# A change to a kernel

A Trainium2 kernel in raw Bass. Each change is traced through the code before it is run; then its result is given, and at the end why.

## The inputs

From the reference program:

~~~python
kernel_name = 'mk_recurrent_d1_jaxref_r8_604d7a'
~~~

The reference program's inputs, by name, type and shape:

~~~text
L0_attn_x: float32 [4, 1024, 128]
L0_attn_ln1_w: float32 [6, 128]
L0_attn_ln1_b: float32 [6, 128]
L0_attn_wq: float32 [6, 128, 128]
L0_attn_wk: float32 [6, 128, 128]
L0_attn_wv: float32 [6, 128, 128]
L0_attn_wo: float32 [6, 128, 128]
L0_attn_bo: float32 [6, 128]
L0_attn_ln2_w: float32 [6, 128]
L0_attn_ln2_b: float32 [6, 128]
L0_attn_w1: float32 [6, 128, 512]
L0_attn_w2: float32 [6, 512, 128]
L0_ffn_router_w: float32 [8, 128]
L0_ffn_router_b: float32 [8]
L0_ffn_expert_w: float32 [8, 128, 128]
L0_ffn_expert_b: float32 [8, 128]
~~~

## The kernel

This version passes the check below. Parts that the changes do not touch are left out, as marked.

~~~python
from contextlib import ExitStack
import concourse.bass as bass
from concourse import mybir
ALU = mybir.AluOpType
ACT = mybir.ActivationFunctionType
AX_X = mybir.AxisListType.X
F32 = mybir.dt.float32
F32R = mybir.dt.float32r
I32 = mybir.dt.int32
EPS = 1e-5
SLOPE = 0.01
def build_program(nc, x_in, ln_params, wq, wk, wv, wo, bo, w1, w2, router_wT, router_b, expert_wT, expert_b, out):
    NBATCH, T, D = x_in.shape
    L = wq.shape[0]
    FF = w1.shape[2]
    E = router_wT.shape[1]
    H = 8
    DH = D // H
    P = 128
    NT = T // P
    HALF = T // 2
    NC = FF // P
    NF = 2 * NC
    assert NBATCH == 4 and D == P and NT == 8 and NC == 4 and E == 8
    with ExitStack() as ctx:
        def sb(name, shape, dt=F32):
            return ctx.enter_context(nc.sbuf_tensor(name, shape, dt))
# ... lines 28 to 31 left out
        psT = ps("psT", [P, T])
        psM = ps("psM", [P, T])
# ... lines 34 to 42 stand in the diff
        wv_all = sb("wv_all", [P, L, D])
        wo_all = sb("wo_all", [P, L, D])
        w1_all = sb("w1_all", [P, L, FF])
        w2_all = sb("w2_all", [P, L, NC, D])
# ... lines 47 to 53 left out
        ident = sb("ident", [P, P])
# ... lines 55 to 64 left out
        rstd = sb("rstd", [P, 2, NT])
        shift = sb("shift", [P, 2, NT])
        xh1 = sb("xh1", [P, 2, T])
        xnT = sb("xnT", [P, T])
# ... lines 69 to 86 left out
        xn2_hi = sb("xn2_hi", [P, T], F32R)
        xn2_lo = sb("xn2_lo", [P, T], F32R)
        hsl = sb("hsl", [P, 2, HALF])
        hid = sb("hid", [P, NC, HALF])
        ewn = sb("ewn", [P, E, D])
        ew_hi = sb("ew_hi", [P, E, D], F32R)
        ew_lo = sb("ew_lo", [P, E, D], F32R)
        rwT = sb("rwT", [P, E])
        rb_bc = sb("rb_bc", [P, E])
        eb_diag = sb("eb_diag", [NT * E, NT, D])
        lg = sb("lg", [P, NT, E])
# ... lines 98 to 122 stand in the diff
                S[name] = sem(name)
            return S[name]
        def wait(eng, name, value):
            if isinstance(value, int) and value <= 0:
                return
            eng.wait_ge(sig(name), value)
        def tile(a, t):
            return a[:, t * P:(t + 1) * P]
# ... lines 131 to 134 left out
        def xb(a, b, lo=0, n=T):
            if isinstance(b, int):
                return a[:, b, lo:lo + n]
            return a[:, :, :].rearrange("p b t -> p (b t)")[:, bass.ds(b * T + lo, n)]
        def of_layer(a, l, lo, n):
# ... lines 140 to 142 left out
            if isinstance(l, int):
                return flat[:, l * w + lo:l * w + lo + n]
            return flat[:, bass.ds(l * w + lo, n)]
        def param(k, l):
# ... lines 147 to 157 stand in the diff
            with eng.Fori(1, L) as l:
# ... lines 159 to 174 left out
        def _(sp):
            sp.dma_start(xraw[:, 0, :], x_in[0].rearrange("(p t) d -> p (t d)", p=P)) \
                .then_inc(sig("x_first_loaded"), 16)
            sp.dma_start(ewn[:, :, :], expert_wT).then_inc(sig("expert_loaded"), 16)
# ... lines 179 to 184 stand in the diff
                sp.dma_start(wv_all[:, l, :], wv[l]).then_inc(sig("attn_loaded"), 16)
                sp.dma_start(wo_all[:, l, :], wo[l]).then_inc(sig("attn_loaded"), 16)
                sp.dma_start(w1_all[:, l, :], w1[l]).then_inc(sig("ffn_loaded"), 16)
                sp.dma_start(w2_all[:, l, :, :], w2[l].rearrange("(p c) d -> p c d", c=NC)) \
                    .then_inc(sig("ffn_loaded"), 16)
            for b in range(NBATCH):
                sp.wait_ge(sig("out_ready"), b + 1)
                sp.dma_start(out[b].rearrange("(p t) d -> p (t d)", p=P), xraw[:, b, :]) \
                    .then_inc(sig("stored"), 16)
            sp.wait_ge(sig("stored"), 16 * NBATCH)
        @block.tensor
        def _(pe):
            def transposes(dst, src):
                for t in range(NT):
                    last = nc.tensor.transpose(tile(dst, t), tile(src, t), ident[:, :])
                return last
            def split_product(dst, hi_w, lo_w, hi_x, lo_x):
                nc.tensor.matmul(dst, hi_w, hi_x, start=True, stop=False)
# ... lines 203 to 216 stand in the diff
                pe.wait_ge(sig("pickT_ready"), b + 1)
                wait(pe, "bias_added", 2 * b + half)
                for t in range(4):
# ... lines 220 to 256 stand in the diff
                cols = slice(half * HALF, (half + 1) * HALF)
                split_product(psH[:, i % 2, :], w1_hi[:, c, :], w1_lo[:, c, :], xn2_hi[:, cols], xn2_lo[:, cols]) \
                    .then_inc(sig("h_done"), 1)
# ... lines 260 to 265 stand in the diff
                    last = nc.tensor.matmul(tile(psY, t), tile(hid[:, i % NC, :], t), of_layer(w2_all, l, c * D, D),
                                            start=(c == 0 and t == 0), stop=(c == NC - 1), skip_group_check=True)
                if c == NC - 1:
                    last.then_inc(sig("y_done"), 1)
            def slot(l, j):
# ... lines 271 to 273 left out
                def ffn_step(i):
                    if ffn:
                        if i < NF:
                            if i == 0 and j == 2:
                                pe.wait_ge(sig("w1_staged"), l + 1)
# ... lines 279 to 284 stand in the diff
                    pe.wait_ge(sig("xnT_ready"), n + 1)
                    if j == 0:
                        pe.wait_ge(sig("wkv_staged"), l + 1)
                    for h in (0, 1):
                        last = nc.tensor.matmul(psT[:, h * HALF:(h + 1) * HALF], wk_s[:, :],
                                                xnT[:, h * HALF:(h + 1) * HALF], start=True, stop=True)
                    last.then_inc(sig("k_done"), 1)
                    wait(pe, "x1_added", n)
                    for t in range(NT):
                        last = nc.tensor.matmul(tile(psM, t), tile(xnT, t), of_layer(wq_all, l, 0, D),
                                                start=True, stop=True)
                    last.then_inc(sig("q_done"), 1)
# ... lines 297 to 301 left out
                if attn:
                    pe.wait_ge(sig("expk_ready"), n + 1)
                    transposes(psT, expk).then_inc(sig("tk_done"), 1)
# ... lines 305 to 311 left out
                if attn:
# ... lines 313 to 315 left out
                    for t in range(NT):
                        last = nc.tensor.matmul(psS[:, 0:D], tile(xh1[:, j % 2, :], t), tile(expkT, t),
# ... lines 318 to 325 left out
                if attn:
# ... lines 327 to 330 left out
                    transposes(psT, qsm).then_inc(sig("tq_done"), 1)
                ffn_step(7)
                if norm2:
# ... lines 334 to 336 left out
                    transposes(psT, xh2).then_inc(sig("t2_done"), 1)
                if attn:
# ... lines 339 to 341 left out
                    for t in range(NT):
                        last = nc.tensor.matmul(tile(psM, t), tile(qsmT, t), mix[:, :], start=True, stop=True)
                    last.then_inc(sig("attn_done"), 1)
                ffn_step(8)
                if norm1_next(l, j):
                    pe.wait_ge(sig("xh1a_ready"), 4 * (n + 2))
                    pe.wait_ge(sig("xh1b_ready"), n + 2)
                    pe.wait_ge(sig("qsmT_ready"), n + 1)
                    wait(pe, "xn2_ready", n)
                    transposes(psT, xh1[:, (j + 1) % 2, :]).then_inc(sig("t1_done"), 1)
                ffn_step(9)
            pe.wait_ge(sig("ffn_loaded"), 16 * 2 * L)
# ... lines 354 to 362 stand in the diff
            slots(pe, slot)
        @block.scalar
        def _(act):
            act.dma_start(rwT[:, :], router_wT).then_inc(sig("router_loaded"), 16)
            act.dma_start(rb_bc[:, :], router_b.rearrange("(a e) -> a e", a=1).broadcast_to([P, E])) \
                .then_inc(sig("router_loaded"), 16)
# ... lines 369 to 412 stand in the diff
                .then_inc(sig("ew_hi_ready"), 1)
# ... lines 414 to 420 stand in the diff
                    last = nc.scalar.activation(gate[:, b, :], gate[:, b, :], ACT.Silu)
                last.then_inc(sig("gate_ready"), 1)
            def slot(l, j):
                (attn, _), (norm2, lm), (ffn, _) = items(l, j)
                n = 4 * l + j
                f = n - 2
                def slope(i):
                    if ffn:
# ... lines 429 to 439 stand in the diff
                        wait(act, "t2_done", n - 1)
                    dst = xh1[:, (j + 1) % 2, :] if norm == 0 else xh2
                    batch = (j + 1) % 4 if norm == 0 else (j - 1) % 4
                    for t in tiles:
                        nc.scalar.activation(tile(dst, t), xb(X, batch, t * P, P), ACT.Identity,
                                             bias=shift[:, norm, t:t + 1], scale=rstd[:, norm, t:t + 1]) \
                            .then_inc(sig(("xh1a_ready", "xh2_ready")[norm]), 1)
# ... lines 447 to 461 left out
                if attn:
                    act.wait_ge(sig("tk_done"), n + 1)
                    nc.scalar.activation(expkT[:, :], psT[:, :], ACT.Copy).then_inc(sig("expkT_ready"), 1)
# ... lines 465 to 474 left out
                if attn:
                    act.wait_ge(sig("tq_done"), n + 1)
                    nc.scalar.activation(qsmT[:, :], psT[:, :], ACT.Copy).then_inc(sig("qsmT_ready"), 1)
                slope(7)
                if norm2:
                    act.wait_ge(sig("t2_done"), n)
                    wait(act, "xn2_lo_ready", 2 * (n - 1))
                    if j == 1:
# ... lines 483 to 497 stand in the diff
            def tile_statistics(norm, name, src, tiles=range(NT)):
                for t in tiles:
                    last = nc.vector.bn_stats(st[:, norm, t, :], src(t))
                last.then_inc(sig(name + "_st"), 1)
            def token_statistics(norm, name, st_count, count):
                dve.wait_ge(sig(name + "_st"), st_count)
                nc.vector.tensor_tensor(negmean[:, norm, :], st[:, norm, :, 1], st[:, norm, :, 4], ALU.add)
                nc.vector.tensor_tensor(sdiff[:, norm, :], st[:, norm, :, 1], st[:, norm, :, 4], ALU.subtract)
                nc.vector.tensor_tensor(sdev[:, norm, :], st[:, norm, :, 2], st[:, norm, :, 5], ALU.add) \
                    .then_inc(sig(name + "_sum"), 1)
                dve.wait_ge(sig(name + "_sum"), count)
                nc.vector.tensor_tensor(sdiff[:, norm, :], sdiff[:, norm, :], sdiff[:, norm, :], ALU.mult)
                nc.vector.tensor_scalar(negmean[:, norm, :], negmean[:, norm, :], -0.5, None, ALU.mult)
                nc.vector.tensor_scalar(sdev[:, norm, :], sdev[:, norm, :], 1.0 / D, EPS, ALU.mult, ALU.add) \
                    .then_inc(sig(name + "_sq"), 1)
                dve.wait_ge(sig(name + "_sq"), count)
# ... lines 514 to 530 stand in the diff
                nc.vector.tensor_tensor(lg[:, :, :], psS[:, 0:NT * E].rearrange("p (t e) -> p t e", e=E),
                                        rb_bc[:, :].unsqueeze(1).broadcast_to([P, NT, E]), ALU.add) \
                    .then_inc(sig("lg_ready"), 1)
                dve.wait_ge(sig("lg_ready"), b + 1)
                nc.vector.tensor_reduce(lmax[:, :], lg[:, :, :], AX_X, ALU.max).then_inc(sig("lmax_ready"), 1)
                dve.wait_ge(sig("lmax_ready"), b + 1)
                nc.vector.tensor_tensor(eq[:, :, :], lg[:, :, :],
                                        lmax[:, :].unsqueeze(2).broadcast_to([P, NT, E]), ALU.is_equal) \
                    .then_inc(sig("eq_ready"), 1)
                nc.vector.tensor_tensor(lg[:, :, :], lg[:, :, :],
                                        lmax[:, :].unsqueeze(2).broadcast_to([P, NT, E]), ALU.subtract) \
                    .then_inc(sig("lsub_ready"), 1)
                dve.wait_ge(sig("eq_ready"), b + 1)
                nc.vector.tensor_tensor(eq[:, :, :], eq[:, :, :],
                                        rank[:, :].unsqueeze(1).broadcast_to([P, NT, E]), ALU.mult) \
                    .then_inc(sig("score_ready"), 1)
                dve.wait_ge(sig("score_ready"), b + 1)
                nc.vector.tensor_reduce(lmax2[:, :], eq[:, :, :], AX_X, ALU.max).then_inc(sig("lmax2_ready"), 1)
                dve.wait_ge(sig("lmax2_ready"), b + 1)
                nc.vector.tensor_tensor(eq[:, :, :], eq[:, :, :],
                                        lmax2[:, :].unsqueeze(2).broadcast_to([P, NT, E]), ALU.is_equal) \
                    .then_inc(sig("first_ready"), 1)
            def pick_weight(b):
                dve.wait_ge(sig("lexp_ready"), b + 1)
                nc.vector.tensor_reduce(lsum[:, :], le[:, :, :], AX_X, ALU.add).then_inc(sig("lsum_ready"), 1)
                dve.wait_ge(sig("lsum_ready"), b + 1)
# ... lines 557 to 611 stand in the diff
            input_variances(0)
            dve.wait_ge(sig("x_loaded"), 16 * (NBATCH - 1))
            input_statistics(1, 0)
# ... lines 615 to 624 left out
            dve.wait_ge(sig("rank_ready"), E)
# ... lines 626 to 646 stand in the diff
                f = n - 2
                par = j % 2
                fbatch = (j - 2) % 4
                nbatch = (j - 1) % 4
                def leaky(i):
                    if ffn:
# ... lines 653 to 658 stand in the diff
                    wait(dve, "xnT_ready", n)
# ... lines 660 to 662 left out
                    nc.vector.tensor_copy(wv_s[:, :], of_layer(wv_all, l, 0, D)).then_inc(sig("wkv_staged"), 1)
# ... lines 664 to 667 left out
                if ffn:
                    dve.wait_ge(sig("xn2_ready"), f + 1)
                    wait(dve, "h_done", NF * f)
                    nc.vector.tensor_copy(xn2_hi[:, :], xn2[:, :]).then_inc(sig("xn2_hi_ready"), 1)
# ... lines 672 to 695 left out
                if attn:
# ... lines 697 to 704 left out
                    if j == 0:
                        dve.wait_ge(sig("bias_done"), l + 1)
                        nc.vector.tensor_copy(bias_row[:, :], psS[:, 0:D]).then_inc(sig("bias_ready"), 1)
                if norm1_next(l, j):
                    wait(dve, "y_added", 2 * (n - 3) + 2)
# ... lines 710 to 717 stand in the diff
                        .then_inc(sig("qsum_ready"), 1)
                leaky(4)
                if attn:
                    dve.wait_ge(sig("qsum_ready"), n + 1)
                    nc.vector.reciprocal(qrec[:, :], qsum[:, :]).then_inc(sig("qrec_ready"), 1)
                    nc.vector.reciprocal(krec[:, :], ksum[:, par:par + 1]).then_inc(sig("krec_ready"), 1)
                    dve.wait_ge(sig("g_done"), n + 1)
# ... lines 725 to 734 left out
                if attn:
                    dve.wait_ge(sig("mix_done"), n + 1)
                    dve.wait_ge(sig("krec_ready"), n + 1)
                    nc.vector.scalar_tensor_tensor(mix[:, :], psS[:, 0:D], krec[:, 0:1], bias_row[:, :],
                                                   ALU.mult, ALU.add).then_inc(sig("mix_ready"), 1)
                if norm1_next(l, j):
                    normalise_rest(n + 1, (j + 1) % 4, (j + 1) % 2)
                leaky(7)
# ... lines 743 to 748 stand in the diff
                        nc.vector.tensor_copy(w1_hi[:, :, :],
# ... lines 750 to 752 left out
            dve.wait_ge(sig("attn_loaded"), 16 * 4 * L)
# ... lines 754 to 762 stand in the diff
            for b in range(NBATCH):
                if b == NBATCH - 1:
# ... lines 765 to 768 left out
        def _(pool):
# ... lines 770 to 781 stand in the diff
                .then_inc(sig("mask_step"), 1)
# ... lines 783 to 786 left out
            for e in range(E):
                nc.gpsimd.memset(rank[:, e:e + 1], float(E - e)).then_inc(sig("rank_ready"), 1)
            def reciprocal_deviations(norm, name, count):
                pool.wait_ge(sig(name + "_var"), count)
                nc.gpsimd.tensor_tensor(rstd[:, norm, :], veps[:, norm, :], minus_half[:, :], ALU.pow) \
                    .then_inc(sig(name + "_rstd"), 1)
# ... lines 793 to 820 stand in the diff
                        cols = slice(h * HALF, (h + 1) * HALF)
                        nc.gpsimd.tensor_tensor(xn2_lo[:, cols], xn2[:, cols], xn2_hi[:, cols].bitcast(F32),
                                                ALU.subtract).then_inc(sig("xn2_lo_ready"), 1)
# ... lines 824 to 847 stand in the diff
                nc.gpsimd.tensor_tensor(xraw[:, b, :], xraw[:, b, :], gate[:, b, :], ALU.add) \
# ... lines 849 to 877 left out
~~~

## The check

Each version is built for the chip and then run in the instruction-level simulator with its race detector on. The run must end, and the outputs must be finite and agree with the reference within bounds. A version can fail by a data race, a semaphore race, a deadlock, NaN or inf, wrong values, a read of memory that it has not written, or a refusal by the build. The simulator fills memory that was never written with NaN and refuses most reads of bytes that still belong to an earlier tile.

## Change 1, to the kernel above

~~~diff
--- before.py
+++ after.py
@@ -34,9 +34,8 @@
         psY = ps("psY", [P, HALF])
         psS = ps("psS", [P, HALF])
         psH = ps("psH", [P, 2, HALF])
-        tokens = sb("tokens", [P, 2 * NBATCH, T])
-        xraw = tokens[:, 0:NBATCH, :]
-        X = tokens[:, NBATCH:, :]
+        xraw = sb("xraw", [P, NBATCH, T])
+        X = sb("X", [P, NBATCH, T])
         gate = sb("gate", [P, NBATCH, T])
         wq_all = sb("wq_all", [P, L, D])
         wk_all = sb("wk_all", [P, L, D])
@@ -98,25 +97,29 @@
         lmax = sb("lmax", [P, NT])
         eq = sb("eq", [P, NT, E])
         lmax2 = sb("lmax2", [P, NT])
-        pick = sb("pick", [P, NT, E])
+        pick = sb("pick", [P, 2, NT, E])
         le = sb("le", [P, NT, E])
         lsum = sb("lsum", [P, NT])
         lrec = sb("lrec", [P, NT])
         pickT = sb("pickT", [NT * E, P])
         NBUF = 4
         ebuf = sb("ebuf", [P, NBUF, E, D])
-        ACT_PRODUCT = (0, 1, 2, 3, 4, 5, 6, 7)
         DVE_SUM = (3, 7)
-        def act_products(t):
-            return sum(u < t for u in ACT_PRODUCT)
-        def dve_products(t):
-            return 2 * t - act_products(t)
-        def dve_sums(t):
-            return sum(u < t for u in DVE_SUM)
-        def pool_sums(t):
-            return t - dve_sums(t)
-        def through(upto, b, t):
-            return upto(NT) * b + upto(t + 1) if t >= 0 else upto(NT) * (b - 1) + upto(NT + t + 1)
+        def expert_tokens(b):
+            return xnT[:, :] if b < 2 else hid[:, 2 * b - 4:2 * b - 2, :].rearrange("p c t -> p (c t)")
+        def expert_bank(b, t, half):
+            if b < 2 and t % 2 == 0:
+                return psM[:, half * HALF:(half + 1) * HALF]
+            return psH[:, half, :]
+        def dve_sums(b, t):
+            return len(DVE_SUM) * b + sum(u <= t for u in DVE_SUM)
+        def pool_sums(b, t):
+            return NT * b + t + 1 - dve_sums(b, t)
+        def summed_before(b, t):
+            b, t = (b, t - NBUF) if t >= NBUF else (b - 1, t - NBUF + NT)
+            return dve_sums(b, t) if t in DVE_SUM else pool_sums(b, t)
+        def in_slot(b):
+            return 0 if b < NBATCH - 1 else 1
         S = {}
         def sig(name):
             if name not in S:
@@ -147,11 +150,6 @@
             if isinstance(l, int):
                 return lnp[:, k, l:l + 1]
             return lnp[:, k, bass.ds(l, 1)]
-        def batches(eng, body):
-            body(0, True)
-            with eng.Fori(1, NBATCH - 1) as b:
-                body(b, True)
-            body(NBATCH - 1, False)
         def slots(eng, slot):
             for j in range(4):
                 slot(0, j)
@@ -179,6 +177,9 @@
             for b in range(1, NBATCH):
                 sp.dma_start(xraw[:, b, :], x_in[b].rearrange("(p t) d -> p (t d)", p=P)) \
                     .then_inc(sig("x_loaded"), 16)
+            sp.wait_ge(sig("eb_zeroed"), 1)
+            for t in range(NT):
+                sp.dma_start(eb_diag[E * t:E * (t + 1), t, :], expert_b).then_inc(sig("eb_loaded"), 16)
             for l in range(L):
                 sp.dma_start(wk_all[:, l, :], wk[l]).then_inc(sig("attn_loaded"), 16)
                 sp.dma_start(wq_all[:, l, :], wq[l]).then_inc(sig("attn_loaded"), 16)
@@ -203,14 +204,16 @@
                 nc.tensor.matmul(dst, lo_w, hi_x, start=False, stop=False)
                 return nc.tensor.matmul(dst, hi_w, lo_x, start=False, stop=True)
             def normalised_tiles(b):
-                pe.wait_ge(sig("const_ready"), 5)
+                pe.wait_ge(sig("const_ready"), 4)
                 pe.wait_ge(sig("xh0_ready"), b + 1)
-                transposes(psT, xh1[:, 0, :]).then_inc(sig("t0_done"), 1)
+                wait(pe, "xn0T_ready", b)
+                transposes(psT, xh1[:, in_slot(b), :]).then_inc(sig("t0_done"), 1)
             def logits(b):
                 pe.wait_ge(sig("router_loaded"), 32)
                 pe.wait_ge(sig("xn0T_ready"), b + 1)
+                wait(pe, "lg_ready", b)
                 for t in range(NT):
-                    last = nc.tensor.matmul(psS[:, t * E:(t + 1) * E], tile(xnT, t), rwT[:, :],
+                    last = nc.tensor.matmul(psS[:, t * E:(t + 1) * E], tile(expert_tokens(b), t), rwT[:, :],
                                             start=True, stop=True)
                 last.then_inc(sig("logits_done"), 1)
             def picked_bias(b, half):
@@ -220,37 +223,40 @@
                     last = nc.tensor.matmul(tile(psY, t), pickT[:, :], eb_diag[:, 4 * half + t, :],
                                             start=True, stop=True)
                 last.then_inc(sig("ebias_done"), 1)
-            def expert_batch(b, more):
-                for t in range(NT):
-                    if t % 4 == 0:
-                        pe.wait_ge(sig("xn0_lo_ready"), 2 * b + t // 4 + 1)
-                    bank = (psM[:, :], psH[:, :, :].rearrange("p a b -> p (a b)"))[t % 2]
-                    wait(pe, "picked_dve", through(dve_products, b, t - 2))
-                    wait(pe, "picked_act", through(act_products, b, t - 2))
-                    for h in range(2):
-                        split_product(bank[:, h * HALF:(h + 1) * HALF], tile(xn2_hi, t), tile(xn2_lo, t),
-                                      ew_hi[:, 4 * h:4 * h + 4, :], ew_lo[:, 4 * h:4 * h + 4, :]) \
-                            .then_inc(sig("experts_done"), 1)
-                    if t in (1, 3) and not (isinstance(b, int) and b == 0):
-                        picked_bias(b - 1, t // 2)
-                    if t == 3 and more:
-                        normalised_tiles(b + 1)
-                    if t == 5 and more:
-                        logits(b + 1)
-                    if t == 5:
-                        pe.wait_ge(sig("const_ready"), 5)
-                        wait(pe, "bias_added", 2 * b)
-                        nc.tensor.transpose(psY[0:NT * E, 0:P], pick[:, :, :].rearrange("p t e -> p (t e)"),
-                                            ident[:, :]).then_inc(sig("pickT_done"), 1)
+            def expert_step(b, t):
+                if t % 4 == 0:
+                    pe.wait_ge(sig("xn0_lo_ready"), 2 * b + t // 4 + 1)
+                before = t - 1 if b >= 2 else t - 2
+                for h, picked in enumerate(("picked_dve", "picked_act")):
+                    wait(pe, picked, NT * b + before + 1)
+                    split_product(expert_bank(b, t, h), tile(xn2_hi, t), tile(xn2_lo, t),
+                                  ew_hi[:, 4 * h:4 * h + 4, :], ew_lo[:, 4 * h:4 * h + 4, :]) \
+                        .then_inc(sig("experts_done"), 1)
+                if t in (1, 3) and b > 0:
+                    picked_bias(b - 1, t // 2)
+                if t == 5:
+                    pe.wait_ge(sig("const_ready"), 4)
+                    wait(pe, "bias_added", 2 * b)
+                    nc.tensor.transpose(psY[0:NT * E, 0:P], pick[:, b % 2, :, :].rearrange("p t e -> p (t e)"),
+                                        ident[:, :]).then_inc(sig("pickT_done"), 1)
             normalised_tiles(0)
             logits(0)
             pe.wait_ge(sig("ew_split"), 1)
             pe.wait_ge(sig("eb_loaded"), 16 * NT)
-            batches(pe, expert_batch)
-            for half in range(2):
-                picked_bias(NBATCH - 1, half)
+            for b in range(2):
+                for t in range(NT):
+                    expert_step(b, t)
+                    if t == 3:
+                        normalised_tiles(b + 1)
+                    if t == 5:
+                        logits(b + 1)
+                    if t == 6 and b == 1:
+                        normalised_tiles(3)
+            logits(3)
             def w1_step(f, i):
                 half, c = i // NC, i % NC
+                if isinstance(f, int) and f == 0 and i < 2:
+                    pe.wait_ge(sig(("picked_dve", "picked_act")[i]), NT * NBATCH)
                 if c == 0:
                     pe.wait_ge(sig("xn2_lo_ready"), 2 * f + half + 1)
                 wait(pe, "hid_ready", NF * f + i - 1)
@@ -260,6 +266,8 @@
             def w2_step(f, l, i):
                 c = i % NC
                 pe.wait_ge(sig("hid_ready"), NF * f + i + 1)
+                if isinstance(f, int) and f == 0 and i == 0:
+                    pe.wait_ge(sig("bias_added"), 2 * NBATCH)
                 if c == 0:
                     wait(pe, "y_added", 2 * f + i // NC)
                 for t in range(4):
@@ -279,6 +287,10 @@
                             w1_step(f, i)
                         if i >= 2:
                             w2_step(f, lf, i - 2)
+                    elif attn and i < NT:
+                        expert_step(n + 2, i)
+                    elif attn and n == 1:
+                        picked_bias(NBATCH - 1, i - NT)
                 ffn_step(0)
                 ffn_step(1)
                 if attn:
@@ -354,9 +366,8 @@
             pe.wait_ge(sig("attn_loaded"), 16 * 4 * L)
             pe.wait_ge(sig("param_loaded"), 16 * 2)
             pe.wait_ge(sig("ones_ready"), 1)
-            pe.wait_ge(sig("picked_dve"), NBATCH * dve_products(NT))
-            pe.wait_ge(sig("picked_act"), NBATCH * act_products(NT))
-            pe.wait_ge(sig("bias_added"), 2 * NBATCH)
+            pe.wait_ge(sig("lg_ready"), NBATCH)
+            pe.wait_ge(sig("xn0T_ready"), NBATCH)
             pe.wait_ge(sig("xh1a_ready"), 4)
             pe.wait_ge(sig("xh1b_ready"), 1)
             transposes(psT, xh1[:, 0, :]).then_inc(sig("t1_done"), 1)
@@ -369,44 +380,38 @@
             act.dma_start(lnp[:, :, :], ln_params).then_inc(sig("param_loaded"), 16)
             act.dma_start(bo_row[:, :, :], bo.rearrange("l (a d) -> a l d", a=1)).then_inc(sig("param_loaded"), 16)
             def normalise_input(b, tiles):
+                k = in_slot(b)
                 if tiles.start == 0:
-                    act.wait_ge(sig("ln1_shift"), b + 1)
-                    wait(act, "t0_done", b)
-                    wait(act, "x0_ready", b)
+                    act.wait_ge(sig("in_shift"), b + 1)
+                    if k == 0:
+                        wait(act, "t0_done", b)
+                        wait(act, "x0_ready", b)
                 for t in tiles:
-                    last = nc.scalar.activation(tile(xh1[:, 0, :], t), xb(xraw, b, t * P, P), ACT.Identity,
-                                                bias=shift[:, 0, t:t + 1], scale=rstd[:, 0, t:t + 1])
+                    last = nc.scalar.activation(tile(xh1[:, k, :], t), xb(xraw, b, t * P, P), ACT.Identity,
+                                                bias=shift[:, k, t:t + 1], scale=rstd[:, k, t:t + 1])
                 if tiles.stop == NT:
                     last.then_inc(sig("xh0_ready"), 1)
             def residual_stream(b):
                 act.wait_ge(sig("xh0_ready"), b + 1)
-                nc.scalar.activation(xb(X, b), xh1[:, 0, :], ACT.Copy).then_inc(sig("x0_ready"), 1)
+                nc.scalar.activation(xb(X, b), xh1[:, in_slot(b), :], ACT.Copy).then_inc(sig("x0_ready"), 1)
             def feature_major(b):
                 act.wait_ge(sig("t0_done"), b + 1)
-                wait(act, "xn0_lo_ready", 2 * b)
-                nc.scalar.activation(xnT[:, :], psT[:, :], ACT.Copy).then_inc(sig("xn0T_ready"), 1)
+                if b < 2:
+                    wait(act, "xn0_lo_ready", 2 * b)
+                nc.scalar.activation(expert_tokens(b), psT[:, :], ACT.Copy).then_inc(sig("xn0T_ready"), 1)
             def router_exponentials(b):
                 act.wait_ge(sig("lsub_ready"), b + 1)
                 nc.scalar.activation(le[:, :, :], lg[:, :, :], ACT.Exp).then_inc(sig("lexp_ready"), 1)
-            def expert_batch(b, more):
-                for t in range(NT):
-                    if t in ACT_PRODUCT:
-                        act.wait_ge(sig("experts_done"), 2 * NT * b + 2 * t + 2)
-                        act.wait_ge(sig("pick_ready"), b + 1)
-                        wait(act, "dve_summed", through(dve_sums, b, t - NBUF))
-                        wait(act, "pool_summed", through(pool_sums, b, t - NBUF))
-                        bank = (psM[:, HALF:], psH[:, 1, :])[t % 2]
-                        for e in range(4):
-                            last = nc.scalar.activation(ebuf[:, t % NBUF, 4 + e, :], tile(bank, e), ACT.Copy,
-                                                        scale=pick[:, t, 4 + e:5 + e])
-                        last.then_inc(sig("picked_act"), 1)
-                    if more and t < 3:
-                        normalise_input(b + 1, range(3 * t, min(3 * t + 3, NT)))
-                    if more and t == 4:
-                        feature_major(b + 1)
-                        residual_stream(b + 1)
-                    if more and t == 6:
-                        router_exponentials(b + 1)
+            def expert_step(b, t):
+                act.wait_ge(sig("experts_done"), 2 * NT * b + 2 * t + 2)
+                act.wait_ge(sig("pick_ready"), b + 1)
+                if NT * b + t >= NBUF:
+                    act.wait_ge(sig("dve_summed" if (t - NBUF) % NT in DVE_SUM else "pool_summed"),
+                                summed_before(b, t))
+                for e in range(4):
+                    last = nc.scalar.activation(ebuf[:, t % NBUF, 4 + e, :], tile(expert_bank(b, t, 1), e), ACT.Copy,
+                                                scale=pick[:, b % 2, t, 4 + e:5 + e])
+                last.then_inc(sig("picked_act"), 1)
             normalise_input(0, range(NT))
             act.wait_ge(sig("expert_loaded"), 16)
             nc.scalar.activation(ew_hi[:, :, :], ewn[:, :, :], ACT.Copy) \
@@ -414,7 +419,29 @@
             feature_major(0)
             residual_stream(0)
             router_exponentials(0)
-            batches(act, expert_batch)
+            for b in range(2):
+                for t in range(NT):
+                    expert_step(b, t)
+                    if t < 3:
+                        normalise_input(b + 1, range(3 * t, min(3 * t + 3, NT)))
+                    if t == 4:
+                        feature_major(b + 1)
+                        residual_stream(b + 1)
+                    if t == 5 and b == 1:
+                        normalise_input(3, range(NT))
+                    if t == 6:
+                        router_exponentials(b + 1)
+                    if t == 7 and b == 1:
+                        feature_major(3)
+                        residual_stream(3)
+            act.wait_ge(sig("t0_done"), 3)
+            act.wait_ge(sig("x0_ready"), 3)
+            act.wait_ge(sig("ln1_shift"), 1)
+            for t in range(4):
+                nc.scalar.activation(tile(xh1[:, 0, :], t), xb(X, 0, t * P, P), ACT.Identity,
+                                     bias=shift[:, 0, t:t + 1], scale=rstd[:, 0, t:t + 1]) \
+                    .then_inc(sig("xh1a_ready"), 1)
+            router_exponentials(3)
             def gates():
                 act.wait_ge(sig("bias_added"), 2 * NBATCH)
                 for b in range(NBATCH):
@@ -429,11 +456,13 @@
                         act.wait_ge(sig("h_done"), NF * f + i + 1)
                         nc.scalar.activation(hsl[:, i % 2, :], psH[:, i % 2, :], ACT.Copy, scale=SLOPE) \
                             .then_inc(sig("hsl_ready"), 1)
+                    elif attn:
+                        expert_step(n + 2, i)
                 def normalise(norm, tiles):
                     if not (norm2, norm1_next(l, j))[norm == 0]:
                         return
                     if tiles.start == 0 and norm == 0:
-                        act.wait_ge(sig("ln1_shift"), NBATCH + n + 2)
+                        act.wait_ge(sig("ln1_shift"), n + 2)
                         wait(act, "g_done", n)
                     elif tiles.start == 0:
                         wait(act, "ln2_shift", n)
@@ -483,15 +512,8 @@
                         act.wait_ge(sig("ln2_staged"), l + 1)
                     nc.scalar.activation(xn2[:, :], psT[:, :], ACT.Identity, bias=lns[:, 3:4], scale=lns[:, 2:3]) \
                         .then_inc(sig("xn2_ready"), 1)
-                if isinstance(n, int) and n == 0:
+                if isinstance(n, int) and n == 2:
                     gates()
-            act.wait_ge(sig("t0_done"), NBATCH)
-            act.wait_ge(sig("x0_ready"), NBATCH)
-            act.wait_ge(sig("ln1_shift"), NBATCH + 1)
-            for t in range(4):
-                nc.scalar.activation(tile(xh1[:, 0, :], t), xb(X, 0, t * P, P), ACT.Identity,
-                                     bias=shift[:, 0, t:t + 1], scale=rstd[:, 0, t:t + 1]) \
-                    .then_inc(sig("xh1a_ready"), 1)
             slots(act, slot)
         @block.vector
         def _(dve):
@@ -514,17 +536,19 @@
                 nc.vector.scalar_tensor_tensor(veps[:, norm, :], sdiff[:, norm, :], 0.25, sdev[:, norm, :],
                                                ALU.mult, ALU.add).then_inc(sig(name + "_var"), 1)
             def input_statistics(b, half):
-                tile_statistics(0, "ln1", lambda t: xb(tokens, b, t * P, P), range(4 * half, 4 * half + 4))
+                tile_statistics(in_slot(b), "in", lambda t: xb(xraw, b, t * P, P), range(4 * half, 4 * half + 4))
             def input_variances(b):
-                wait(dve, "ln1_shift", b)
-                token_statistics(0, "ln1", 2 * b + 2, b + 1)
+                if in_slot(b) == 0:
+                    wait(dve, "in_shift", b)
+                token_statistics(in_slot(b), "in", 2 * b + 2, b + 1)
             def split_input(b, half):
                 cols = slice(half * HALF, (half + 1) * HALF)
+                src = expert_tokens(b)
                 wait(dve, "experts_done", 2 * NT * (b - 1) + NT * (half + 1))
                 dve.wait_ge(sig("xn0T_ready"), b + 1)
-                nc.vector.tensor_copy(xn2_hi[:, cols], xnT[:, cols]).then_inc(sig("xn0_hi_ready"), 1)
+                nc.vector.tensor_copy(xn2_hi[:, cols], src[:, cols]).then_inc(sig("xn0_hi_ready"), 1)
                 dve.wait_ge(sig("xn0_hi_ready"), 2 * b + half + 1)
-                nc.vector.tensor_tensor(xn2_lo[:, cols], xnT[:, cols], xn2_hi[:, cols].bitcast(F32),
+                nc.vector.tensor_tensor(xn2_lo[:, cols], src[:, cols], xn2_hi[:, cols].bitcast(F32),
                                         ALU.subtract).then_inc(sig("xn0_lo_ready"), 1)
             def route(b):
                 dve.wait_ge(sig("logits_done"), b + 1)
@@ -557,55 +581,52 @@
                 nc.vector.reciprocal(lrec[:, :], lsum[:, :]).then_inc(sig("lrec_ready"), 1)
                 dve.wait_ge(sig("first_ready"), b + 1)
                 dve.wait_ge(sig("lrec_ready"), b + 1)
-                wait(dve, "pickT_done", b)
-                wait(dve, "picked_act", act_products(NT) * b)
-                nc.vector.tensor_tensor(pick[:, :, :], eq[:, :, :],
+                wait(dve, "pickT_done", b - 1)
+                wait(dve, "picked_act", NT * (b - 1))
+                nc.vector.tensor_tensor(pick[:, b % 2, :, :], eq[:, :, :],
                                         lrec[:, :].unsqueeze(2).broadcast_to([P, NT, E]), ALU.mult) \
                     .then_inc(sig("pick_ready"), 1)
                 dve.wait_ge(sig("pick_ready"), b + 1)
             def add_bias(b, half):
                 dve.wait_ge(sig("ebias_done"), 2 * b + half + 1)
-                wait(dve, "pool_summed", through(pool_sums, b, 4 * half + 3))
-                wait(dve, "dve_summed", through(dve_sums, b, 4 * half + 3))
+                dve.wait_ge(sig("pool_summed"), pool_sums(b, 4 * half + 3))
+                dve.wait_ge(sig("dve_summed"), dve_sums(b, 4 * half + 3))
                 nc.vector.tensor_tensor(xb(gate, b, half * HALF, HALF), xb(gate, b, half * HALF, HALF), psY[:, :],
                                         ALU.add).then_inc(sig("bias_added"), 1)
-            def expert_batch(b, more):
-                for t in range(NT):
-                    for h in range(2):
-                        if h == 1 and t in ACT_PRODUCT:
-                            continue
-                        dve.wait_ge(sig("experts_done"), 2 * NT * b + 2 * t + h + 1)
-                        wait(dve, "dve_summed", through(dve_sums, b, t - NBUF))
-                        wait(dve, "pool_summed", through(pool_sums, b, t - NBUF))
-                        bank = (psM[:, h * HALF:(h + 1) * HALF], psH[:, h, :])[t % 2]
-                        nc.vector.tensor_tensor(
-                            ebuf[:, t % NBUF, 4 * h:4 * h + 4, :],
-                            bank.rearrange("p (e d) -> p e d", d=D),
-                            pick[:, t, 4 * h:4 * h + 4].unsqueeze(2).broadcast_to([P, 4, D]), ALU.mult) \
-                            .then_inc(sig("picked_dve"), 1)
-                    if t in DVE_SUM:
-                        wait(dve, "picked_dve", through(dve_products, b, t))
-                        wait(dve, "picked_act", through(act_products, b, t))
-                        nc.vector.tensor_reduce(xb(gate, b, t * P, P),
-                                                ebuf[:, t % NBUF, :, :].rearrange("p e d -> p d e"), AX_X, ALU.add) \
-                            .then_inc(sig("dve_summed"), 1)
-                    if t in (2, 4) and not (isinstance(b, int) and b == 0):
-                        add_bias(b - 1, t // 2 - 1)
-                    if t == 0:
-                        split_input(b, 1)
-                    if t in (2, 3) and more:
-                        input_statistics(b + 2, t - 2)
-                    if t == 4 and more:
-                        input_variances(b + 2)
-                    if t == 5 and more:
-                        split_input(b + 1, 0)
-                    if t == 6:
-                        dve.wait_ge(sig("pickT_done"), b + 1)
-                        nc.vector.tensor_copy(pickT[:, :], psY[0:NT * E, 0:P]).then_inc(sig("pickT_ready"), 1)
-                        if more:
-                            route(b + 1)
-                if more:
-                    pick_weight(b + 1)
+            def expert_step(b, t):
+                dve.wait_ge(sig("experts_done"), 2 * NT * b + 2 * t + 1)
+                if NT * b + t >= NBUF:
+                    dve.wait_ge(sig("dve_summed" if (t - NBUF) % NT in DVE_SUM else "pool_summed"),
+                                summed_before(b, t))
+                nc.vector.tensor_tensor(
+                    ebuf[:, t % NBUF, 0:4, :],
+                    expert_bank(b, t, 0).rearrange("p (e d) -> p e d", d=D),
+                    pick[:, b % 2, t, 0:4].unsqueeze(2).broadcast_to([P, 4, D]), ALU.mult) \
+                    .then_inc(sig("picked_dve"), 1)
+                if t in DVE_SUM:
+                    dve.wait_ge(sig("picked_dve"), NT * b + t + 1)
+                    dve.wait_ge(sig("picked_act"), NT * b + t + 1)
+                    nc.vector.tensor_reduce(xb(gate, b, t * P, P),
+                                            ebuf[:, t % NBUF, :, :].rearrange("p e d -> p d e"), AX_X, ALU.add) \
+                        .then_inc(sig("dve_summed"), 1)
+                if t in (2, 4) and b > 0:
+                    add_bias(b - 1, t // 2 - 1)
+                if t == 0:
+                    split_input(b, 1)
+                if t == 5 and b < NBATCH - 1:
+                    split_input(b + 1, 0)
+                if t == 6:
+                    dve.wait_ge(sig("pickT_done"), b + 1)
+                    nc.vector.tensor_copy(pickT[:, :], psY[0:NT * E, 0:P]).then_inc(sig("pickT_ready"), 1)
+            def normalise_rest(item, batch, par):
+                dve.wait_ge(sig("ln1_shift"), item + 1)
+                wait(dve, "g_done", item - 1)
+                for t in range(4, 8):
+                    last = nc.vector.tensor_scalar(tile(xh1[:, par, :], t), xb(X, batch, t * P, P),
+                                                   rstd[:, 0, t:t + 1], shift[:, 0, t:t + 1], ALU.mult, ALU.add)
+                last.then_inc(sig("xh1b_ready"), 1)
+            def norm1_half(batch, half):
+                tile_statistics(0, "ln1", lambda t: xb(X, batch, t * P, P), range(4 * half, 4 * half + 4))
             dve.wait_ge(sig("x_first_loaded"), 16)
             input_statistics(0, 0)
             input_statistics(0, 1)
@@ -626,21 +647,32 @@
             dve.wait_ge(sig("router_loaded"), 32)
             route(0)
             pick_weight(0)
-            dve.wait_ge(sig("x0_ready"), 1)
-            batches(dve, expert_batch)
+            for b in range(2):
+                for t in range(NT):
+                    expert_step(b, t)
+                    if b == 0 and t in (2, 3):
+                        input_statistics(2, t - 2)
+                    if b == 0 and t == 4:
+                        input_variances(2)
+                    if b == 1 and t == 1:
+                        input_statistics(3, 0)
+                        input_statistics(3, 1)
+                        input_variances(3)
+                    if b == 1 and t == 4:
+                        dve.wait_ge(sig("in_shift"), 3)
+                        norm1_half(0, 0)
+                        norm1_half(0, 1)
+                        token_statistics(0, "ln1", 2, 1)
+                    if t == 6:
+                        route(b + 1)
+                pick_weight(b + 1)
+            normalise_rest(0, 0, 0)
+            route(3)
+            pick_weight(3)
             def add_y(f, batch, half):
                 dve.wait_ge(sig("y_done"), 2 * f + half + 1)
                 nc.vector.tensor_tensor(xb(X, batch, half * HALF, HALF), xb(X, batch, half * HALF, HALF), psY[:, :],
                                         ALU.add).then_inc(sig("y_added"), 1)
-            def normalise_rest(item, batch, par):
-                dve.wait_ge(sig("ln1_shift"), NBATCH + item + 1)
-                wait(dve, "g_done", item - 1)
-                for t in range(4, 8):
-                    last = nc.vector.tensor_scalar(tile(xh1[:, par, :], t), xb(X, batch, t * P, P),
-                                                   rstd[:, 0, t:t + 1], shift[:, 0, t:t + 1], ALU.mult, ALU.add)
-                last.then_inc(sig("xh1b_ready"), 1)
-            def norm1_half(batch, half):
-                tile_statistics(0, "ln1", lambda t: xb(X, batch, t * P, P), range(4 * half, 4 * half + 4))
             def slot(l, j):
                 (attn, _), (norm2, _), (ffn, lf) = items(l, j)
                 n = 4 * l + j
@@ -653,6 +685,8 @@
                         dve.wait_ge(sig("hsl_ready"), NF * f + i + 1)
                         nc.vector.tensor_tensor(hid[:, i % NC, :], psH[:, i % 2, :], hsl[:, i % 2, :], ALU.max) \
                             .then_inc(sig("hid_ready"), 1)
+                    elif attn:
+                        expert_step(n + 2, i)
                 if attn and j == 0:
                     wait(dve, "k_done", n)
                     wait(dve, "ctx_done", n)
@@ -710,8 +744,8 @@
                     norm1_half((j + 1) % 4, 1)
                 leaky(3)
                 if norm1_next(l, j):
-                    dve.wait_ge(sig("ln1_shift"), NBATCH + n + 1)
-                    token_statistics(0, "ln1", 2 * NBATCH + 2 * n + 4, NBATCH + n + 2)
+                    dve.wait_ge(sig("ln1_shift"), n + 1)
+                    token_statistics(0, "ln1", 2 * n + 4, n + 2)
                 if attn:
                     dve.wait_ge(sig("expq_ready"), n + 1)
                     nc.vector.tensor_reduce(qsum[:, :], by_head(qe[:, :]), AX_X, ALU.add) \
@@ -743,6 +777,9 @@
                 if not isinstance(n, int) or n + 2 < 4 * L:
                     wait(dve, "y_added", 2 * (n - 2) + 1)
                     norm1_half((j + 2) % 4, 0)
+                if isinstance(n, int) and n == 1:
+                    for half in range(2):
+                        add_bias(NBATCH - 1, half)
                 if j == 1:
                     if attn:
                         wait(dve, "h_done", NF * (4 * l))
@@ -754,9 +791,6 @@
             dve.wait_ge(sig("ffn_loaded"), 16 * 2 * L)
             dve.wait_ge(sig("x0_ready"), NBATCH)
             norm1_half(1, 0)
-            normalise_rest(0, 0, 0)
-            for half in range(2):
-                add_bias(NBATCH - 1, half)
             slots(dve, slot)
             add_y(4 * L - 1, 3, 1)
             dve.wait_ge(sig("gate_ready"), 1)
@@ -770,12 +804,10 @@
             nc.gpsimd.memset(ident[:, :], 0.0).then_inc(sig("const_ready"), 1)
             nc.gpsimd.memset(head_mask[:, :], 1.0).then_inc(sig("const_ready"), 1)
             nc.gpsimd.memset(minus_half[:, :], -0.5).then_inc(sig("const_ready"), 1)
-            nc.gpsimd.memset(eb_diag[:, :, :], 0.0).then_inc(sig("const_ready"), 1)
-            pool.wait_ge(sig("const_ready"), 4)
+            nc.gpsimd.memset(eb_diag[:, :, :], 0.0).then_inc(sig("eb_zeroed"), 1)
+            pool.wait_ge(sig("const_ready"), 3)
             nc.gpsimd.affine_select(out=ident[:, :], in_=ident[:, :], compare_op=ALU.not_equal, fill=1.0, base=0,
                                     pattern=[[-1, P]], channel_multiplier=1).then_inc(sig("const_ready"), 1)
-            for t in range(NT):
-                pool.dma_start(eb_diag[E * t:E * (t + 1), t, :], expert_b).then_inc(sig("eb_loaded"), 16)
             by = head_mask[:, :].rearrange("p (g d) -> p g d", d=DH)
             nc.gpsimd.affine_select(out=by, in_=by, compare_op=ALU.is_ge, fill=0.0, base=0,
                                     pattern=[[-DH, H], [0, DH]], channel_multiplier=1) \
@@ -793,28 +825,26 @@
                 pool.wait_ge(sig(name + "_rstd"), count)
                 nc.gpsimd.tensor_tensor(shift[:, norm, :], negmean[:, norm, :], rstd[:, norm, :], ALU.mult) \
                     .then_inc(sig(name + "_shift"), 1)
-            def expert_batch(b, more):
-                for t in range(NT):
-                    if t in DVE_SUM:
-                        continue
-                    wait(pool, "picked_dve", through(dve_products, b, t))
-                    wait(pool, "picked_act", through(act_products, b, t))
-                    a = ebuf[:, t % NBUF, :, :]
-                    nc.gpsimd.tensor_tensor(a[:, 0:4, :], a[:, 0:4, :], a[:, 4:8, :], ALU.add) \
-                        .then_inc(sig("sum4"), 1)
-                    wait(pool, "sum4", through(pool_sums, b, t))
-                    nc.gpsimd.tensor_tensor(a[:, 0:2, :], a[:, 0:2, :], a[:, 2:4, :], ALU.add) \
-                        .then_inc(sig("sum2"), 1)
-                    wait(pool, "sum2", through(pool_sums, b, t))
-                    nc.gpsimd.tensor_tensor(xb(gate, b, t * P, P), a[:, 0, :], a[:, 1, :], ALU.add) \
-                        .then_inc(sig("pool_summed"), 1)
-                    if more and t == 4:
-                        pool.wait_ge(sig("xh0_ready"), b + 2)
-                        reciprocal_deviations(0, "ln1", b + 3)
+            def expert_sum(b, t):
+                pool.wait_ge(sig("picked_dve"), NT * b + t + 1)
+                pool.wait_ge(sig("picked_act"), NT * b + t + 1)
+                a = ebuf[:, t % NBUF, :, :]
+                nc.gpsimd.tensor_tensor(a[:, 0:4, :], a[:, 0:4, :], a[:, 4:8, :], ALU.add) \
+                    .then_inc(sig("sum4"), 1)
+                pool.wait_ge(sig("sum4"), pool_sums(b, t))
+                nc.gpsimd.tensor_tensor(a[:, 0:2, :], a[:, 0:2, :], a[:, 2:4, :], ALU.add) \
+                    .then_inc(sig("sum2"), 1)
+                pool.wait_ge(sig("sum2"), pool_sums(b, t))
+                nc.gpsimd.tensor_tensor(xb(gate, b, t * P, P), a[:, 0, :], a[:, 1, :], ALU.add) \
+                    .then_inc(sig("pool_summed"), 1)
             def slot(l, j):
                 (attn, _), (norm2, _), (ffn, _) = items(l, j)
                 n = 4 * l + j
                 f = n - 2
+                def sums(*tiles):
+                    if attn and not ffn:
+                        for t in tiles:
+                            expert_sum(n + 2, t)
                 if ffn:
                     pool.wait_ge(sig("xn2_hi_ready"), f + 1)
                     for h in range(2):
@@ -824,24 +854,38 @@
                 if norm2:
                     wait(pool, "xh2_ready", NT * (n - 1))
                     reciprocal_deviations(1, "ln2", n)
+                sums(0, 1, 2)
                 if norm1_next(l, j):
                     pool.wait_ge(sig("xh1a_ready"), 4 * (n + 1))
                     pool.wait_ge(sig("xh1b_ready"), n + 1)
-                    reciprocal_deviations(0, "ln1", NBATCH + n + 2)
+                    reciprocal_deviations(0, "ln1", n + 2)
+                sums(4)
                 if attn:
                     pool.wait_ge(sig("qrec_ready"), n + 1)
                     wait(pool, "tq_done", n)
                     nc.gpsimd.tensor_tensor(by_head(qsm[:, :]), by_head(qe[:, :]), over_head(qrec[:, :]), ALU.mult) \
                         .then_inc(sig("qsm_ready"), 1)
+                sums(5, 6)
                 if attn and j == 1:
                     pool.wait_ge(sig("w1_hi_ready"), l + 1)
                     nc.gpsimd.tensor_tensor(w1_lo[:, :, :],
                                             of_layer(w1_all, l, 0, FF).rearrange("p (m c) -> p c m", c=NC),
                                             w1_hi[:, :, :].bitcast(F32), ALU.subtract).then_inc(sig("w1_staged"), 1)
-            reciprocal_deviations(0, "ln1", 1)
+            reciprocal_deviations(0, "in", 1)
             pool.wait_ge(sig("xh0_ready"), 1)
-            reciprocal_deviations(0, "ln1", 2)
-            batches(pool, expert_batch)
+            reciprocal_deviations(0, "in", 2)
+            for b in range(2):
+                for t in range(NT):
+                    if t not in DVE_SUM:
+                        expert_sum(b, t)
+                    if b == 0 and t == 4:
+                        pool.wait_ge(sig("xh0_ready"), 2)
+                        reciprocal_deviations(0, "in", 3)
+                    if b == 1 and t == 1:
+                        reciprocal_deviations(1, "in", 4)
+                    if b == 1 and t == 4:
+                        pool.wait_ge(sig("xh0_ready"), 3)
+                        reciprocal_deviations(0, "ln1", 1)
             slots(pool, slot)
             for b in range(NBATCH):
                 pool.wait_ge(sig("gated"), b + 1)
~~~

### Trace

1. Hunks in order.
- `tokens` becomes `xraw` and `X`. `pick` gains a leading 2. Helpers `expert_tokens`, `expert_bank`, `dve_sums(b,t)`, `pool_sums(b,t)`, `summed_before`, `in_slot` replace the old counts.
- `batches` goes. SP issues the eight `eb_diag` DMAs after `eb_zeroed`.
- PE: `const_ready` 4, new waits on `xn0T_ready` and `lg_ready`, `expert_step`, batches 0 and 1 in a prologue, batches 2 and 3 inside slots 0 and 1, guards in `w1_step` and `w2_step`.
- ACT: `in_*` semaphores, slot 1 for batch 3, `expert_step` in `slope`, `gates()` at n == 2.
- DVE: the same split, earlier `normalise_rest(0,0,0)`, `add_bias(3,·)` at n == 1, `ln1` counts less NBATCH.
- Pool: `eb_zeroed`, `expert_sum`, `sums(...)`, `in` and `ln1` reciprocals.

2. Space. `xraw` plus `X` equals `tokens`. `pick` grows by 8·8·4 = 256 bytes per partition. PSUM tensors are unchanged: psT 2, psM 2, psY 1, psS 1, psH 2 banks. Growth is small.

3. Constants. `const_ready` now counts ident, head_mask and minus_half = 3, then affine_select = 4, and PE waits for 4. The eb_diag memset increments `eb_zeroed`; SP waits for it before its DMAs, and PE waits `eb_loaded` 16·8 = 128, the full count of all eight. The memset-to-DMA and DMA-to-matmul orders both hold.

4. Do the sum counts agree? Pool sums six tiles per batch (0,1,2,4,5,6), DVE two (3,7). `pool_sums(0,0)` = 1; `pool_sums(1,4)` = 8+5-3 = 10; `pool_sums(3,7)` = 32-8 = 24. For step (2,0), `summed_before` gives (1,4), pool count 10, the previous owner of ebuf slot 0. Step (2,3) gives (1,7), `dve_sums` = 4. In slots, `sums(0,1,2)`, `sums(4)`, `sums(5,6)` make six. The counts match.

5. Are the expert banks free? For b < 2, even tiles use psM, odd psH; step (1,0) waits for picked 7, the reading of (0,6), and (1,1) waits for 8. For b >= 2 all use psH: (2,0) waits for 16, covering (1,7), and (2,1) waits for 17. Half 0 is read by DVE, half 1 by ACT, and each wait matches its reader. In slot 0 the q matmuls write psM after `ffn_step(0)`, whose picked waits of 16 cover (1,6). At n = 2, `w1_step` i = 0 waits `picked_dve` 32 and i = 1 `picked_act` 32. No bank is overwritten early.

6. Operand splits. `split_input(3,0)` at step (2,5) waits `experts_done` 16·2+8 = 40: tiles 0 to 3 of batch 2 finished. `split_input(3,1)` waits 48. At n = 2 DVE rewrites `xn2_hi` with `wait(dve, "h_done", 0)`, which waits for nothing. Is PE's half 1 of step (3,7) finished? DVE's own wait there is only 63, but tile 7 is in DVE_SUM, so DVE also waited `picked_act` 32, and ACT had waited `experts_done` 64. That closes it, and Pool's `xn2_lo` write follows `xn2_hi_ready`.

7. `hid` as tokens. Batch 2 takes hid 0:2, batch 3 takes 2:4, written by ACT before `xn0T_ready`. PE reads them in `logits`, DVE in `split_input`. The first FFN write to `hid` is DVE at n = 2, after `route(3)` waited `logits_done` 4 and after its own splits. For xnT, batch 1's write waits `xn0_lo_ready` 2 and `t0_done` 2; PE issued that transpose after `logits(0)`, and the Trainium skill's TensorE page has MATMULs complete in program order.

8. `x0_ready` 1 was removed from DVE, yet `norm1_half(0,0)` reads X[0] at (1,4). DVE waits `in_shift` 3; Pool produced it after `xh0_ready` 2; ACT's `normalise_input(1)` waited `x0_ready` 1. The write is ordered.

9. Slot 0 of the statistics. The third `in` reciprocal waits `xh0_ready` 2; the first `ln1` one waits `xh0_ready` 3, after batch 2 used rstd and shift. DVE rewrites negmean only after `in_shift` 3. Batch 3 uses index 1, and Pool's fourth call is (1,"in",4). The `ln1` counts: two halves give `ln1_st` 2, count 1; before slots 3; in slot 0, 4 = 2·0+4, count 2. ACT waits n+2 = 2. These agree.

10. `normalise_rest(0,0,0)` writes xh1[:,0,] tiles 4 to 7 and waits only `ln1_shift` 1. Are batch 2's readers finished? PE's transpose: `route(2)` waited `logits_done` 3, which followed `xn0T_ready` 3 and so `t0_done` 3. ACT's `residual_stream(2)` was issued at (1,4), and `pick_weight(2)` waited `lexp_ready` 3, incremented by a later ACT instruction. ScalarE is described as strict FIFO. The order holds on that queue. For xh1[:,1,], DVE waited `x0_ready` 4 first, and ACT's feature_major(3) waited `t0_done` 4.

11. `pick` two deep. `pick_weight(3)` overwrites index 1 after `pickT_done` 2 and `picked_act` 16, both batch 1's last reads; DVE's own reads are covered by its `picked_dve` 16 wait at step (1,7). `lg` and `le` for batch 3 follow `pick_weight(2)`. psS: `logits(3)` waits `lg_ready` 3, and slots wait 4.

12. psY. Transpose at t = 5 waits `bias_added` 2b, picked_bias waits `pickT_ready` b+1. For batch 3, picked_bias half 1 waits `bias_added` 7 at `ffn_step(9)`; DVE adds half 0 after `leaky(7)`, needing only `ffn_step(8)`, pool 21 and dve 7. PE's t1 transposes between need `normalise_rest(2)`, which precedes `leaky(7)`. No cycle. `w2_step` f = 0 waits 8. `gates()` at n = 2 waits 8, which covers Pool's 24 sums.

13. Prologue progress. PE (1,6) then waits `xh0_ready` 4, from ACT after (1,5), from `in_shift` 4 at Pool (1,1), from DVE (1,1). ACT's exponentials at t = 6 need `route(2)`, which needs `logits(2)` at PE t = 5. DVE's `route(3)` needs ACT (1,7). All move.

14. Slot progress. PE step t now needs DVE and ACT step t-1, one tighter than the FFN schedule; Pool at n = 1 takes the `ln2` reciprocal before `sums(0,1,2)`, while DVE step 4 needs the first of these. The visible placings agree: `qrec` follows `leaky(4)`, `ln1` variance follows `leaky(3)`, Pool's tile 4 follows that. Several `leaky` and `slope` placings and the `ln2` statistics are in left-out lines, so this cannot be fully closed, and no printed line makes a cycle.

15. Weighing. The data orders checked all close. The riskiest new access is the `xn2_hi` rewrite at n = 2, closed by `dve.wait_ge(sig("picked_act"), NT * b + t + 1)`. The remaining risk is a deadlock through unprinted placings. The forecast is a pass.

Verdict before the run: it passes the check (chance of passing: 80 in 100).

### Result

The version passed the check.

## Why change 1 passed

A near version failed with a data race:

~~~text
RaceCondition: Single-core race (core 0)
WRITE(xnT) without proper synchronization with prior op READ(xnT) which is DVE instruction #166, but this WRITE is only synchronized with DVE instructions through #164.
Prior Instruction I-3062 : DVE TensorCopy wait:S[xn0T_ready]>=3 out=[dt.float32r@xn2_hi_set+512:[[1024, 128], [1, 512]]] in=[dt.float32@xnT_set+512:[[1024, 128], [1, 512]]]  update:S[xn0_hi_ready]++1
[cut]
~~~

From that version to this one:

~~~diff
--- before.py
+++ after.py
@@ -107,5 +107,5 @@
         DVE_SUM = (3, 7)
         def expert_tokens(b):
-            return xnT[:, :] if b < NBATCH - 1 else hid[:, 0:2, :].rearrange("p c t -> p (c t)")
+            return xnT[:, :] if b < 2 else hid[:, 2 * b - 4:2 * b - 2, :].rearrange("p c t -> p (c t)")
         def expert_bank(b, t, half):
             if b < 2 and t % 2 == 0:
@@ -397,5 +397,5 @@
             def feature_major(b):
                 act.wait_ge(sig("t0_done"), b + 1)
-                if b < NBATCH - 1:
+                if b < 2:
                     wait(act, "xn0_lo_ready", 2 * b)
                 nc.scalar.activation(expert_tokens(b), psT[:, :], ACT.Copy).then_inc(sig("xn0T_ready"), 1)
~~~

The place most likely to break is the token storage of batch 2, because batch 2's experts now run inside slot 0. There `expert_step(2, 0)` on DVE calls `split_input(2, 1)`, while the same slot needs `xnT` for the attention input.

The line that keeps this right is `return xnT[:, :] if b < 2 else hid[:, 2 * b - 4:2 * b - 2, :]...`. Batch 2 uses `hid` 0:2 and batch 3 uses 2:4. The last expert split from `xnT` is then `split_input(1, 1)`. DVE issues it before `route(3)`, and PE waits `lg_ready` 4 before the slots' first transposes.

The near version kept batch 2 in `xnT`. Its message names a DVE TensorCopy with `wait:S[xn0T_ready]>=3`, so b = 2, and input `xnT_set+512`, so half 1. That is `split_input(2, 1)`. The write was synchronized with DVE only through #164, and the read was #166. The writer is not named and its line is left out; it is likely slot 0's copy into `xnT`.

`hid` is free until DVE's first FFN write at n = 2, after the `logits_done` 4 wait and DVE's own splits. The deciding rule, that a write must be ordered after earlier reads of its bytes, comes from the message.

The trace in hindsight. The forecast was right. Step 7 came nearest to the deciding point: it placed batches 2 and 3 in `hid` and closed the later `hid` write. For `xnT` it checked only batch 1's write (`xn0_lo_ready` 2, `t0_done` 2), not slot 0's overwrite, the place where the near version raced. Step 15 ranked the `xn2_hi` rewrite as riskiest instead; its closing wait recounts to 8·3+7+1 = 32. Step 14 rested on left-out `leaky` and `slope` placings; the pass settles that doubt for the simulator. Step 10 rests on the skill page's strict FIFO for ScalarE; the simulator pass does not settle it for the chip.

To carry over. When prologue work moves into a loop slot, list every buffer the moved steps still read and find the slot's own write to each. Here the late split reads `hid`, since nothing ordered the slot's `xnT` write after it.
